# A change to a kernel

A Trainium2 kernel in Tile. Each change is traced through the code before it is run; then its result is given, and at the end why.

## The inputs

From the reference program:

~~~python
kernel_name = 'mk_conv_attn_hybrid_d4_conv_nchw96_1eb0de'
~~~

The reference program's inputs, by name, type and shape:

~~~text
x: float32 [4, 96, 64, 64]
L0_conv_in_norm_g: float32 [96]
L0_conv_in_norm_b: float32 [96]
L0_conv_in_proj_w: float32 [384, 96]
L0_conv_conv_w: float32 [192, 1, 3, 3]
L0_conv_conv_b: float32 [192]
L0_conv_x_proj_w: float32 [4, 38, 192]
L0_conv_dt_w: float32 [4, 192, 6]
L0_conv_dt_b: float32 [4, 192]
L0_conv_A_logs: float32 [768, 16]
L0_conv_Ds: float32 [768]
L0_conv_out_norm_g: float32 [192]
L0_conv_out_norm_b: float32 [192]
L0_conv_out_proj_w: float32 [96, 192]
L1_conv_weight: float32 [96, 96, 3, 3]
L1_conv_bias: float32 [96]
L1_conv_offset_w: float32 [18, 96, 3, 3]
L1_conv_offset_b: float32 [18]
L1_conv_mask_w: float32 [9, 96, 3, 3]
L1_conv_mask_b: float32 [9]
L2_attn_w1: float32 [192, 96]
L2_attn_bn1_gamma: float32 [192]
L2_attn_bn1_beta: float32 [192]
L2_attn_bn1_mean: float32 [192]
L2_attn_bn1_var: float32 [192]
L2_attn_r: float32 [192, 192]
L2_attn_i: float32 [192, 192]
L2_attn_rb: float32 [192]
L2_attn_ib: float32 [192]
L2_attn_w2: float32 [96, 192]
L2_attn_bn2_gamma: float32 [96]
L2_attn_bn2_beta: float32 [96]
L2_attn_bn2_mean: float32 [96]
L2_attn_bn2_var: float32 [96]
L2_ffn_W1: float32 [384, 96]
L2_ffn_b1: float32 [384]
L2_ffn_W2: float32 [96, 384]
L2_ffn_b2: float32 [96]
L3_attn_Wqkv: float32 [96, 288]
L3_attn_bqkv: float32 [288]
L3_attn_Wff: float32 [96, 96]
L3_attn_bff: float32 [96]
L3_ffn_W1: float32 [384, 96]
L3_ffn_b1: float32 [384]
L3_ffn_W2: float32 [96, 384]
L3_ffn_b2: float32 [96]
~~~

## The kernel

This version passes the check below. Parts that the changes do not touch are left out, as marked.

~~~python
from contextlib import ExitStack
import numpy as np
import concourse.bass as bass
import concourse.tile as tile
from concourse import mybir
F32 = mybir.dt.float32
F16 = mybir.dt.float16
BF16 = mybir.dt.bfloat16
F8 = mybir.dt.float8e5
I32 = mybir.dt.int32
U32 = mybir.dt.uint32
AF = mybir.ActivationFunctionType
ALU = mybir.AluOpType
PSUM = bass.MemoryType.PSUM
DRAM = bass.MemoryType.DRAM
B, C, H, W = 4, 96, 64, 64
L = H * W
DI, NS, R, KG = 192, 16, 6, 4
D2 = DI - 128
T = 1024
NT = L // T
CH = 512
NCH = L // CH
NR = CH // W
PW = W + 2
GW = W + 3
GE = GW * GW
D8 = 8
NG = DI // 64
NX = 2 * NS + R + 1
# ... lines 31 to 33 left out
def prepare(x, **w):
# ... lines 35 to 38 left out
    def put(col, v):
        vecs[: v.shape[0], col] = v
# ... lines 41 to 44 left out
    put(V_CBC, np.concatenate([cb[128:], cb[128:]]))
    put(V_OGA, w["L0_conv_out_norm_g"][:128])
    put(V_OGC, w["L0_conv_out_norm_g"][128:])
    put(V_OBA, w["L0_conv_out_norm_b"][:128])
    put(V_OBC, w["L0_conv_out_norm_b"][128:])
    put(V_L1B, w["L1_conv_bias"])
    for q in range(3):
        put(V_F2B1 + q, w["L2_ffn_b1"][q * 128 : (q + 1) * 128])
        put(V_F3B1 + q, w["L3_ffn_b1"][q * 128 : (q + 1) * 128])
    put(V_F2B2, w["L2_ffn_b2"])
    put(V_F3B2, w["L3_ffn_b2"])
    put(V_BFF, w["L3_attn_bff"])
    vecs[NX - 1, V_X1] = 1.0
    wi = w["L0_conv_in_proj_w"].T
    a["w_in"] = c(np.concatenate([wi[:, :128], wi[:, 128:192], wi[:, 128:192], wi[:, 192:]], axis=1))
    cw = w["L0_conv_conv_w"].reshape(DI, 9).T
    a["cw"] = c(np.concatenate([cw, cw[:, 128:]], axis=1))
    xp = w["L0_conv_x_proj_w"]
    xp = np.concatenate([xp[:, R:], xp[:, :R], np.zeros((KG, 1, DI), f)], axis=1).transpose(0, 2, 1)
    a["xp_a"] = c(xp[:, :128].transpose(1, 0, 2))
    a["xp_c"] = c(np.stack([np.concatenate([xp[2 * p, 128:], xp[2 * p + 1, 128:]]) for p in range(2)], axis=1))
    dtw = np.concatenate([w["L0_conv_dt_w"], w["L0_conv_dt_b"][:, :, None]], axis=2)
    a["dtw"] = c(dtw.transpose(2, 0, 1))
    al = w["L0_conv_A_logs"].reshape(KG, DI // D8, D8, NS)
    a["al"] = c(al.transpose(3, 2, 0, 1).reshape(128, KG * DI // D8))
    ds = w["L0_conv_Ds"].reshape(KG, NG, 64).transpose(2, 1, 0)
    a["ds"] = c(np.concatenate([ds, ds]))
    wo = w["L0_conv_out_proj_w"].T
    a["wo_a"] = c(wo[:128])
    a["wo_c"] = c(wo[128:])
    ow = w["L1_conv_offset_w"].reshape(18, C, 9)
    om = np.concatenate([ow[0::2], ow[1::2], w["L1_conv_mask_w"].reshape(9, C, 9)])
    a["wom"] = c(om.transpose(1, 2, 0))
    ob = w["L1_conv_offset_b"]
    put(V_OMB, np.concatenate([ob[0::2], ob[1::2], w["L1_conv_mask_b"]]))
    a["wdc"] = c(w["L1_conv_weight"].reshape(C, C, 9).transpose(1, 2, 0))
    a["vecs"] = vecs
    a["w1"] = c(w["L2_attn_w1"].T)
    a["bn2"] = c(np.stack([w["L2_attn_bn2_" + q] for q in ("gamma", "beta", "mean", "var")]))
    a["bn1"] = c(np.stack([w["L2_attn_bn1_" + q] for q in ("gamma", "beta", "mean", "var")]))
    a["rdid"] = c(np.stack([np.diagonal(w["L2_attn_r"]), np.diagonal(w["L2_attn_i"])]))
    a["rbib"] = c(np.stack([w["L2_attn_rb"], w["L2_attn_ib"]]))
    a["w2"] = c(w["L2_attn_w2"].T.reshape(2, 96, C).transpose(1, 0, 2))
    for n in (2, 3):
        a[f"f{n}w1"] = c(w[f"L{n}_ffn_W1"].T)
        a[f"f{n}w2"] = c(w[f"L{n}_ffn_W2"].T.reshape(3, 128, C).transpose(1, 0, 2))
    wq = np.concatenate([w["L3_attn_Wqkv"], w["L3_attn_bqkv"][None]], axis=0)
    a["wkv"] = c(wq[:, 96:])
    a["wqT"] = c(wq[:, :96].T)
    a["wff"] = c(w["L3_attn_Wff"])
    a["ident"] = np.eye(128, dtype=f)
    grp = np.arange(C) // 3
    a["grp3"] = ((grp[:, None] == grp[None]) / 3.0).astype(f)
    a["cen96"] = (np.eye(96) - 1.0 / 96).astype(f)
    cen = (np.eye(DI) - 1.0 / DI).astype(f)
    a["cen_a"] = c(cen[:128])
    a["cen_c"] = c(cen[128:])
    eye8 = np.eye(8, dtype=f)
    a["selv"] = np.broadcast_to(eye8, (128, 8, 8)).copy()
    a["selb"] = np.broadcast_to(eye8[:, :, None], (8, 8, 128)).copy()
    p = np.arange(128)
    rep = (p[:, None, None] % 32 == 8 * np.arange(4)[None, :, None] + p[None, None] % 8).astype(f)
    a["rep"] = c(rep)
    a["fold"] = c(
        (p[:, None, None] % 8 + 8 * np.arange(4)[None, :, None] == np.arange(32)[None, None]).astype(f)
    )
    yy, xx = np.divmod(np.arange(L).reshape(32, 128).T, W)
    ki, kj = np.divmod(np.arange(9), 3)
    base = np.stack([yy[:, :, None] - 1 + ki, xx[:, :, None] - 1 + kj], axis=1)
    a["base"] = base.reshape(128, 2, 288).astype(f)
    n64 = np.arange(64)
    def complex_matrix(z):
        re = np.concatenate([z.real, z.imag], axis=-1)
        im = np.concatenate([-z.imag, z.real], axis=-1)
        return np.concatenate([re, im], axis=0).astype(f)
    a["dft1"] = complex_matrix(np.exp(-2j * np.pi * np.outer(n64, n64) / 64) / 8)
    kk = n64[:, None] + 64 * n64[None]
    a["dft2"] = complex_matrix(np.exp(-2j * np.pi * n64[:, None, None] * kk[None] / 4096) / 8)
    a["idft1"] = complex_matrix(np.exp(2j * np.pi * np.outer(n64, n64) / 64) / 8)
    z = np.exp(2j * np.pi * n64[:, None, None] * kk[None] / 4096) / 8
    a["idft2"] = np.concatenate([z.real, -z.imag], axis=0).astype(f)
    head = np.arange(96) // 16
    a["heads"] = ((head[:, None] == head[None]) * 0.25).astype(f)
    return a
def cost(pe=0.0, dve=0.0, act=0.0, pool=0.0):
    return pe, dve, act, pool
NOTHING = cost()
SHARE = cost(3.0, 1.6, 3.4, 2.6)
SAVED = 1.5
def pipe(chains, width, every=1):
    chains, active, n = iter(chains), [], 0
    more = True
    while True:
        if more and len(active) < width and (n % every == 0 or not active):
            n = 0
            chain = next(chains, None)
            if chain is None:
                more = False
            else:
                active.append(chain)
        if not active:
            return
        total = NOTHING
        for chain in list(active):
            step = next(chain, None)
            if step is None:
                active.remove(chain)
            else:
                total = tuple(a + b for a, b in zip(total, step))
        n += 1
        yield total
def pause(rounds):
    for _ in range(rounds):
        yield NOTHING
class Net:
    def __init__(self, ctx, tc, ins):
        self.tc, self.nc, self.ins = tc, tc.nc, ins
        nc = self.nc
        self.const = ctx.enter_context(tc.tile_pool(name="const", bufs=1))
        self.dram = ctx.enter_context(tc.tile_pool(name="scratch", bufs=1, space=DRAM))
        self.psum = ctx.enter_context(tc.tile_pool(name="mm", bufs=3, space=PSUM))
        for name in ("vecs", "ident", "cen96", "grp3", "selv", "selb"):
            setattr(self, name, self.load(name, self.const))
        self.selv96 = self.const.tile([128, 8, 8], F32, name="selv96")
        nc.vector.tensor_scalar_mul(self.selv96, self.selv, 1.0 / C)
        self.selv192 = self.const.tile([128, 8, 8], F32, name="selv192")
        nc.vector.tensor_scalar_mul(self.selv192, self.selv, 1.0 / DI)
        self.eps = self.const.tile([128, 1], F32, name="eps")
        nc.vector.memset(self.eps, 1e-5)
        self.one = self.const.tile([128, 1], F32, name="one")
        nc.vector.memset(self.one, 1.0)
        self.exp_and_log()
    def load(self, name, pool, tag=None):
        src = self.ins[name]
        t = pool.tile(list(src.shape), F32, name="w_" + name, tag=tag or "w_" + name)
        self.nc.sync.dma_start(t, src)
        return t
    def vec(self, col, n=128, p0=0):
        return self.vecs[p0 : p0 + n, col : col + 1]
    def mm(self, name, p=128):
        return self.psum.tile([128, CH], F32, name=name, tag="mm")[:p]
    def exp_and_log(self):
        self.nc.scalar.preload_act_table_set("natural_log_exp_and_others")
    def in_program_order(self):
        last = {}
        why = mybir.DependencyInfo(mybir.DependencyClass.NoSync, mybir.DependencyReason.DATA)
        for ins in list(self.nc.cur_bb.bb.instructions):
            if not ins.is_executable:
                continue
            if ins.engine in last:
                self.tc.add_manual_dep(ins, last[ins.engine], why, reason="program order")
            last[ins.engine] = ins.name
    def inv_sqrt_steps(self, out, var, tmp, p):
        nc, eps = self.nc, self.eps[:p]
        nc.scalar.activation(out, var, AF.Ln, bias=eps)
        nc.scalar.activation(out, out, AF.Exp, scale=-0.5)
        nc.scalar.activation(tmp, out, AF.Square)
        yield cost(act=1.8)
        nc.vector.scalar_tensor_tensor(tmp, var, eps, tmp, ALU.add, ALU.mult)
        nc.vector.tensor_scalar(tmp, tmp, -0.5, 1.5, ALU.mult, ALU.add)
        nc.vector.tensor_mul(out, out, tmp)
        yield cost(dve=2.2)
    def inv_sqrt(self, out, var, tmp, p):
        for _ in self.inv_sqrt_steps(out, var, tmp, p):
            pass
    def group_norm_stats(self, x, pool, key, stats):
        nc = self.nc
        st = pool.tile([C, NCH, 6], F32, name=f"gnst{key}", tag="gnst")
        for j in range(NCH):
            nc.vector.bn_stats(st[:, j, :], x[:, j * CH : (j + 1) * CH])
            if j % 2:
                yield cost(dve=1.4)
        mv = pool.tile([C, 2], F32, name=f"gnmv{key}", tag="gnmv")
        nc.vector.bn_aggr(mv, st)
        yield cost(dve=0.4)
        gm = self.mm(f"gnps{key}", C)
        nc.tensor.matmul(gm[:, 0:1], lhsT=self.grp3, rhs=mv[:, 0:1], start=True, stop=True)
        yield cost(pe=0.3)
        ms = pool.tile([C, 2], F32, name=f"gnms{key}", tag="gnms")
        nc.vector.tensor_copy(ms[:, 0:1], gm[:, 0:1])
        dv = pool.tile([C, 2], F32, name=f"gndv{key}", tag="gndv")
        nc.vector.tensor_sub(dv[:, 0:1], mv[:, 0:1], ms[:, 0:1])
        nc.vector.scalar_tensor_tensor(dv[:, 1:2], dv[:, 0:1], dv[:, 0:1], mv[:, 1:2], ALU.mult, ALU.add)
        yield cost(dve=0.8)
        gv = self.mm(f"gnpv{key}", C)
        nc.tensor.matmul(gv[:, 0:1], lhsT=self.grp3, rhs=dv[:, 1:2], start=True, stop=True)
        yield cost(pe=0.3)
        yield from self.inv_sqrt_steps(ms[:, 1:2], gv[:, 0:1], dv[:, 0:1], C)
        stats += [ms[:, 0:1], ms[:, 1:2]]
    def centred(self, x, cen, dst, key, pool, bias=None):
        nc = self.nc
        var = self.mm(f"lnv{key}", NCH)
        def chain(j):
# ... lines 238 to 240 left out
            sq = pool.tile([C, CH], F32, name=f"lnq{key}_{j}", tag="lnq", bufs=2)
# ... lines 242 to 253 left out
        yield from pipe((chain(j) for j in range(NCH)), 2)
        self.rstd = pool.tile([NCH, CH], F32, name=f"lns{key}", tag="lns", bufs=1)
        nw = pool.tile([NCH, CH], F32, name=f"lnw{key}", tag="lnw", bufs=1)
        yield from self.inv_sqrt_steps(self.rstd, var, nw, NCH)
    def spread(self, rstd, j, n, key):
        k = rstd.shape[0]
        pb = self.mm(f"lnb{key}_{j}", n)
        self.nc.tensor.matmul(pb, lhsT=self.selb[:k, j, :n], rhs=rstd, start=True, stop=True)
        return pb
def plain(x):
    return x
class Unit:
    def __init__(self, b, k, step, g, i, q):
        self.b, self.k, self.step, self.g, self.i = b, k, step, g, i
        self.s = i + 4 * q
        self.back = k >= 2
        self.j = NT - 1 - step if self.back else step
        self.n = 8 * g + self.s
        self.key = f"{b}_{k}_{self.j}_{g}_{self.s}"
        self.first_of_block = i == 0 and q == 0
        self.first_of_step = self.first_of_block and g == 0
        self.ts = slice(self.j * T, (self.j + 1) * T)
    def along(self, t):
        return t[:, ::-1] if self.back else t
class Layer0:
    def __init__(self, ctx, net, x1):
        self.net, self.x1 = net, x1
        tc, nc, ins = net.tc, net.nc, net.ins
        wp = ctx.enter_context(tc.tile_pool(name="l0w", bufs=1))
# ... lines 283 to 286 left out
        dsum = wp.tile([128, NG], F32, name="dsum")
        nc.vector.reduce_sum(dsum, self.ds, axis=mybir.AxisListType.X)
        self.skip = wp.tile([128, NG, 128], F32, name="skip")
        for g in range(NG):
            nc.vector.tensor_scalar_mul(self.skip[:, g, :], net.ident, dsum[:, g : g + 1])
        self.wc_d = net.dram.tile([C, 9, 256], F32, name="wc_d")
        self.rep = wp.tile([128, 4, 128], BF16, name="rep16")
        with tc.tile_pool(name="l0prep", bufs=1) as tp:
            nc.vector.tensor_copy(self.rep, net.load("rep", tp))
            w_in = net.load("w_in", tp)
            cw = tp.tile([C, 9, 256], F32, name="cwr")
# ... lines 298 to 301 left out
        self.u_d = [dram.tile([DI, L], F32, name=f"u{b}") for b in range(B)]
        self.z_d = [dram.tile([DI, L], F32, name=f"z{b}") for b in range(B)]
        self.de_d = [dram.tile([KG, DI, L], F32, name=f"de{b}") for b in range(B)]
        self.du_d = [dram.tile([KG, 3, DI, L], BF16, name=f"du{b}") for b in range(B)]
        self.bc_d = [dram.tile([KG, 2 * NS, L], F32, name=f"bcd{b}") for b in range(B)]
        self.y_d = [dram.tile([KG, DI, L], F32, name=f"y{b}") for b in range(B)]
        self.sp = ctx.enter_context(tc.tile_pool(name="l0s", bufs=2))
        self.ps = ctx.enter_context(tc.tile_pool(name="l0q", bufs=1, space=PSUM))
        self.ready, self.summed = set(), set()
    def before(self, b):
        net = self.net
        tc, nc, ins = net.tc, net.nc, net.ins
        with tc.tile_pool(name=f"l0u{b}", bufs=1) as up:
            us = []
            yield from self.inputs(b, up, us)
            with tc.tile_pool(name=f"l0b{b}", bufs=1) as sm:
                xp_a, xp_c = (net.load(q, sm) for q in ("xp_a", "xp_c"))
                dtw = sm.tile([NX, KG, DI], F32, name=f"dtw{b}", tag="dtw", bufs=1)
                nc.sync.dma_start(dtw[2 * NS :], ins["dtw"])
                yield from pause(2)
                order = [(0, j) for j in range(NT)] + [(1, j) for j in reversed(range(NT))]
                xdbl = {}
                def chains():
                    yield self.projected(b, *order[0], us, xp_a, xp_c, sm, xdbl)
                    for n, (pr, j) in enumerate(order):
                        for t in range(3):
                            yield self.steps(b, pr, j, t, us, dtw, sm, xdbl)
                            if t == 0 and n + 1 < len(order):
                                yield self.projected(b, *order[n + 1], us, xp_a, xp_c, sm, xdbl)
                yield from pipe(chains(), 4, every=3)
    def inputs(self, b, up, us):
        net = self.net
        tc, nc, ins = net.tc, net.nc, net.ins
        xa = up.tile([128, L], F32, name=f"xa{b}", tag="xa")
        xc = up.tile([128, L], F32, name=f"xc{b}", tag="xc")
        us += [xa, xa.rearrange("p (h w) -> p w h", w=W), xc]
        with tc.tile_pool(name=f"l0a{b}", bufs=1) as big, tc.tile_pool(name=f"l0i{b}", bufs=2) as sm:
            x = big.tile([C, L], F32, name=f"xg{b}", tag="t1")
            nc.sync.dma_start(x, ins["x"][b])
            wc = big.tile([C, 9, 256], F32, name=f"wc{b}", tag="wc")
            nc.sync.dma_start(wc, self.wc_d)
            wz = big.tile([C, DI], F32, name=f"wz{b}", tag="wz")
            nc.sync.dma_start(wz, ins["w_in"][:, 256:])
            pad = big.tile([C, PW, PW], F32, name=f"pad{b}", tag="pad")
# ... lines 346 to 351 left out
            cen = sm.tile([C, C], F32, name=f"cen{b}", tag="cen", bufs=1)
# ... lines 353 to 356 left out
            bias = sm.tile([C, 1], F32, name=f"cenb{b}", tag="cenb", bufs=1)
            nc.scalar.mul(bias, pb[:, 0:1], -1.0)
            yield cost(pe=0.3, act=0.3)
            def rows(j):
                return pad[:, 1 + j * NR : 1 + (j + 1) * NR, 1 : 1 + W]
            def as_rows(t):
                return t.rearrange("p (h w) -> p h w", w=W)
            yield from net.centred(x, cen, lambda j: (rows(j), as_rows), f"0_{b}", sm, bias)
            rs = net.rstd
            def normed_rows(j):
                pb = net.spread(rs, j, C, f"0_{b}")
                yield cost(pe=0.9)
                nc.vector.tensor_mul(rows(j), rows(j), as_rows(pb))
                yield cost(dve=0.7)
                nc.scalar.activation(
                    rows(j), rows(j), AF.Identity, scale=net.vec(V_ING, C), bias=net.vec(V_INB, C)
                )
                yield cost(act=0.8)
            yield from pipe((normed_rows(j) for j in range(NCH)), 3)
            xct_v = xc.rearrange("p (w h) -> p h w", h=H)
            def convolved(j):
# ... lines 378 to 405 left out
                for g, (c0, n) in enumerate(((0, 128), (128, D2))):
                    pz = net.mm(f"pz{g}_{b}_{j}", n)
                    nc.tensor.matmul(pz, lhsT=wz[:, c0 : c0 + n], rhs=rows(j), start=True, stop=True)
                    zt = sm.tile([128, CH], F32, name=f"zt{g}_{b}_{j}", tag=f"zt{g}")
# ... lines 410 to 419 left out
    def projected(self, b, pr, j, us, xp_a, xp_c, sm, xdbl):
        net = self.net
        nc = net.nc
        for q in range(2):
            k = 2 * pr + q
            xd = sm.tile([NX, T], F32, name=f"xd{b}_{k}_{j}", tag=f"xd{q}", bufs=2)
# ... lines 426 to 442 left out
    def steps(self, b, pr, j, t, us, dtw, sm, xdbl):
# ... lines 444 to 447 left out
        def tile_of(name, bufs):
            return sm.tile([128, T], F32, name=f"{name}{tk}", tag=name, bufs=bufs)
# ... lines 450 to 469 left out
        yield cost(act=3.3)
        nc.vector.tensor_add(rl, rl, lw)
        nc.vector.scalar_tensor_tensor(w1, w1, -1.0, ex, ALU.add, ALU.subtract)
        yield cost(dve=3.2)
        nc.vector.tensor_sub(rl, rl, w1)
        yield cost(dve=1.3)
# ... lines 476 to 485 left out
        yield cost(pool=2.4)
        du = sm.tile([128, 3, T], BF16, name=f"du{tk}", tag="du", bufs=2)
        nc.scalar.copy(du[:, 0, :], ex)
        yield cost(act=1.1)
        nc.gpsimd.tensor_sub(ex, ex, du[:, 0, :])
        yield cost(pool=2.4)
        nc.scalar.copy(du[:, 1, :], ex)
        yield cost(act=1.1)
        nc.vector.tensor_sub(du[:, 2, :], ex, du[:, 1, :])
        yield cost(dve=1.6)
# ... lines 496 to 498 left out
        if t == 2:
            self.ready.add((b, pr, j))
        yield NOTHING
    def scan(self):
        units = [
            Unit(b, k, step, g, i, q)
            for b in range(B)
            for k in (1, 3, 0, 2)
            for step in range(NT)
            for g in range(NG)
            for i in range(4)
            for q in range(2)
        ]
        ahead = 4
        loaded = 0
        for n in range(len(units) + 5):
            while loaded < min(n + ahead + 1, len(units)):
                u = units[loaded]
                while (u.b, u.k // 2, u.j) not in self.ready:
                    yield u.b, False
                self.fetch(u, units[loaded - 1] if loaded else None)
                loaded += 1
            def at(m):
                return units[m] if 0 <= m < len(units) else None
            if n == 0:
                self.decay(at(0))
                self.decay(at(1))
                self.inflow(at(0))
            for stage, m in (
                (self.inflow, n + 1),
                (self.total, n - 3 if n % 2 else -1),
                (self.decay, n + 2),
                (self.keep, n - 1),
                (self.recur, n),
                (self.weigh, n - 1),
            ):
                u = at(m)
                if u is not None:
                    if stage == self.total:
                        self.total(u, units[m + 1])
                    else:
                        stage(u)
            if n % 2 == 0 and at(n - 4) is not None and at(n - 4).i == 3:
                self.settle(at(n - 4))
            if n % 2 == 1 and at(n - 5) is not None and at(n - 5).i == 3:
                self.store(at(n - 5))
            yield at(min(n, len(units) - 1)).b, True
    def fetch(self, u, before):
# ... lines 547 to 550 left out
        if u.first_of_step:
            u.bc = sp.tile([128, 2, T], F32, name=f"bc{u.key}", tag="bc")
            for s in range(2):
                src = self.bc_d[b][k][NS * s : NS * s + NS, ts]
                nc.sync.dma_start(u.bc[:, s, :], src.unsqueeze(1).to_broadcast([NS, D8, T]))
            if u.step == 0:
                u.state = sp.tile([128, DI // D8], F32, name=f"st{u.key}", tag="st")
            else:
                u.state = before.state
        else:
            u.bc, u.state = before.bc, before.state
        if u.first_of_block:
            u.du = []
            for q in range(2):
                t = sp.tile([96, T], BF16, name=f"du{u.key}_{q}", tag=f"du{q}")
                nc.sync.dma_start(t, self.du_d[b][k][:, c0 + 32 * q : c0 + 32 * q + 32, ts])
                u.du.append(t)
            u.add = None
            if k == 0 or u.back:
                u.add = sp.tile([128, CH], F32, name=f"ad{u.key}", tag="ad")
                src = self.y_d[b][k - 2] if u.back else self.u_d[b]
                for h in range(2):
                    nc.sync.dma_start(u.add[64 * h : 64 * h + 64], src[c0 : c0 + 64, halves[h]])
            u.sums = {}
        else:
            u.du, u.add, u.sums = before.du, before.add, before.sums
        u.da = sp.tile([128, T], F32, name=f"da{u.key}", tag="da", bufs=5)
        src = self.de_d[b][k][c0 + D8 * u.s : c0 + D8 * u.s + D8, ts]
        nc.sync.dma_start(u.da, src.unsqueeze(0).to_broadcast([NS, D8, T]))
    def decay(self, u):
        a = u.k * (DI // D8) + u.n
        self.net.nc.scalar.activation(u.da, u.da, AF.Exp, scale=self.al[:, a : a + 1])
    def inflow(self, u):
        db = self.ps.tile([128, 2, CH], F32, name=f"db{u.key}", tag="db", bufs=2)
        for h in range(2):
            self.net.nc.tensor.matmul(
                db[:, h, :],
                lhsT=self.rep[:96, u.s % 4, :],
                rhs=u.du[u.s // 4][:, h * CH : (h + 1) * CH],
                start=True,
                stop=True,
            )
        u.db = db.rearrange("p h t -> p (h t)")
    def recur(self, u):
        nc = self.net.nc
        nc.vector.tensor_mul(u.db, u.db, u.bc[:, 0, :])
        u.hh = self.sp.tile([128, T], F32, name=f"hh{u.key}", tag="hh", bufs=3)
        first = 0.0 if u.step == 0 else u.state[:, u.n : u.n + 1]
        nc.vector.tensor_tensor_scan(
            u.along(u.hh), u.along(u.da), u.along(u.db), first, ALU.mult, ALU.add
        )
    def keep(self, u):
        if u.step < NT - 1:
            last = 0 if u.back else T - 1
            self.net.nc.scalar.copy(u.state[:, u.n : u.n + 1], u.hh[:, last : last + 1])
    def weigh(self, u):
        u.hc = self.sp.tile([128, T], F32, name=f"hc{u.key}", tag="hc", bufs=4)
        self.net.nc.gpsimd.tensor_mul(u.hc, u.hh, u.bc[:, 1, :])
    def total(self, u, v):
        nc = self.net.nc
        if u.i == 0:
            py = u.sums["py"] = self.ps.tile([128, CH], F32, name=f"py{u.key}", tag="py")
            if u.add is not None:
                m = self.net.ident if u.back else self.skip[:, u.g, :]
                for q in range(4):
                    qs = slice(32 * q, 32 * q + 32)
                    nc.tensor.matmul(py[qs], lhsT=m[:, qs], rhs=u.add, start=True, stop=False)
        py = u.sums["py"]
        for q, hc in enumerate((u.hc, v.hc)):
            for h in range(2):
                p0 = 64 * h + 32 * q
                nc.tensor.matmul(
                    py[p0 : p0 + 32],
                    lhsT=self.fold[:, u.i, :],
                    rhs=hc[:, h * CH : (h + 1) * CH],
                    start=u.add is None and u.i == 0,
                    stop=(u.i == 3),
                )
    def settle(self, u):
        u.sums["yb"] = self.sp.tile([128, CH], F32, name=f"yb{u.key}", tag="yb")
        self.net.nc.scalar.copy(u.sums["yb"], u.sums["py"])
    def store(self, u):
        yb = u.sums["yb"]
        c0 = 64 * u.g
        for h in range(2):
            hs = slice(u.j * T + h * CH, u.j * T + (h + 1) * CH)
            self.net.nc.sync.dma_start(self.y_d[u.b][u.k][c0 : c0 + 64, hs], yb[64 * h : 64 * h + 64])
        if u.k == 2 and u.g == NG - 1:
            self.summed.add((u.b, u.j))
    def behind(self, b):
        net = self.net
        tc, nc, ins = net.tc, net.nc, net.ins
        HB = 4
        with tc.tile_pool(name=f"l0o{b}", bufs=1) as big, tc.tile_pool(name=f"l0c{b}", bufs=2) as op:
            cen_a, cen_c, wo_a, wo_c = (net.load(q, big) for q in ("cen_a", "cen_c", "wo_a", "wo_c"))
            yta = big.tile([128, L], F32, name=f"yta{b}", tag="yta")
            nc.sync.dma_start(yta, self.y_d[b][3][:128])
            ytc = big.tile([D2, L], F32, name=f"ytc{b}", tag="ytc")
            nc.sync.dma_start(ytc, self.y_d[b][3][128:])
            yta_v, ytc_v = (t.rearrange("p (w h) -> p h w", h=H) for t in (yta, ytc))
            yield from pause(2)
            for j0 in (HB, 0):
                while not all((b, j * CH // T) in self.summed for j in range(j0, j0 + HB)):
                    yield None
                ca = big.tile([128, HB, CH], F32, name=f"ca{b}_{j0}", tag="ca")
                cc = big.tile([D2, HB, CH], F32, name=f"cc{b}_{j0}", tag="cc")
                var = net.mm(f"va{b}_{j0}", 8)
                key = f"o{b}_{j0}"
                def centred(i):
                    j = j0 + i
                    cs = slice(j * CH, (j + 1) * CH)
                    rs = slice(j * NR, (j + 1) * NR)
                    ya = op.tile([128, CH], F32, name=f"ya{b}_{j}", tag="ya")
                    nc.sync.dma_start(ya, self.y_d[b][2][:128, cs])
                    yc = op.tile([D2, CH], F32, name=f"yc{b}_{j}", tag="yc")
                    nc.sync.dma_start(yc, self.y_d[b][2][128:, cs])
                    yield NOTHING
                    yield NOTHING
                    for y, yt in ((ya, yta_v), (yc, ytc_v)):
                        y = y.rearrange("p (h w) -> p h w", w=W)
                        nc.gpsimd.tensor_add(y, y, yt[:, rs, :])
                    yield cost(pool=2.6)
                    for g, (o, c0, n) in enumerate(((ca, 0, 128), (cc, 128, D2))):
                        pc = net.mm(f"pc{g}{b}_{j}", n)
                        ms = slice(c0, c0 + n)
                        nc.tensor.matmul(pc, lhsT=cen_a[:, ms], rhs=ya, start=True, stop=False)
                        nc.tensor.matmul(pc, lhsT=cen_c[:, ms], rhs=yc, start=False, stop=True)
                        sq = op.tile([128, CH], F32, name=f"sq{g}{b}_{j}", tag="sq")[:n]
                        nc.scalar.activation(sq, pc, AF.Square)
                        nc.scalar.copy(o[:, i, :], pc)
                        yield cost(pe=1.7, act=1.2)
                        nc.tensor.matmul(
                            var,
                            lhsT=net.selv192[:n, i, :],
                            rhs=sq,
                            start=(i == 0 and g == 0),
                            stop=(i == HB - 1 and g == 1),
                        )
                        if g == 1:
                            yield cost(pe=1.6)
                yield from pipe((centred(i) for i in range(HB)), 3, every=2)
                rstd = op.tile([8, CH], F32, name=f"rs{b}_{j0}", tag="rs", bufs=1)
                nw = op.tile([8, CH], F32, name=f"nw{b}_{j0}", tag="nw", bufs=1)
                yield from net.inv_sqrt_steps(rstd, var, nw, 8)
                def gated(i):
                    j = j0 + i
                    cs = slice(j * CH, (j + 1) * CH)
                    za = op.tile([128, CH], F32, name=f"za{b}_{j}", tag="za", bufs=3)
                    nc.sync.dma_start(za, self.z_d[b][:128, cs])
                    zc = op.tile([D2, CH], F32, name=f"zc{b}_{j}", tag="zc", bufs=3)
                    nc.sync.dma_start(zc, self.z_d[b][128:, cs])
                    xr = op.tile([C, CH], F32, name=f"xr{b}_{j}", tag="xr", bufs=4)
                    nc.sync.dma_start(xr, ins["x"][b][:, cs])
                    pb = net.spread(rstd, i, 128, key)
                    yield cost(pe=0.9)
                    parts = ((ca, 128, za, V_OGA, V_OBA), (cc, D2, zc, V_OGC, V_OBC))
                    for o, n, z, vg, vb in parts:
                        nc.vector.tensor_mul(o[:, i, :], o[:, i, :], pb[:n])
                    yield cost(dve=1.4)
                    for o, n, z, vg, vb in parts:
                        o = o[:, i, :]
                        nc.scalar.activation(o, o, AF.Identity, scale=net.vec(vg, n), bias=net.vec(vb, n))
                    yield cost(act=1.6)
                    for o, n, z, vg, vb in parts:
                        nc.gpsimd.tensor_mul(o[:, i, :], o[:, i, :], z)
                    yield cost(pool=2.6)
                    po = net.mm(f"po{b}_{j}", C)
                    nc.tensor.matmul(po, lhsT=wo_a, rhs=ca[:, i, :], start=True, stop=False)
                    nc.tensor.matmul(po, lhsT=wo_c, rhs=cc[:, i, :], start=False, stop=True)
                    yield cost(pe=1.8)
                    xo = op.tile([C, CH], F32, name=f"xo{b}_{j}", tag="xo")
                    nc.vector.tensor_add(xo, po, xr)
                    yield cost(dve=0.7)
                    nc.sync.dma_start(self.x1[b][:, cs], xo)
                    yield NOTHING
                yield from pipe((gated(i) for i in range(HB)), 4, every=2)
class Layer1:
    def __init__(self, ctx, net, x1, x2):
        self.net, self.x1, self.x2 = net, x1, x2
        tc, nc = net.tc, net.nc
        self.tables = [net.dram.tile([GE, 4 * C], F32, name=f"table{q}") for q in range(2)]
        self.views = [t.rearrange("(y x) d -> y x d", x=GW) for t in self.tables]
        with tc.tile_pool(name="l1z", bufs=1) as zp:
            zero = zp.tile([128, 4 * C], F32, name="zero")
            nc.vector.memset(zero, 0.0)
            for v in self.views:
                for lo in (0, GW - 2):
                    for q in range(2):
                        nc.sync.dma_start(v[lo + q], zero[:GW])
                        nc.sync.dma_start(v[:, lo + q], zero[:GW])
    def image(self, b):
        tc = self.net.tc
        with tc.tile_pool(name=f"l1i{b}", bufs=1) as ix:
            idx = ix.tile([128, 288], U32, name=f"idx{b}", tag="idx")
            wt = ix.tile([128, 288, 4], F32, name=f"wt{b}", tag="wt")
            yield from self.before(b, idx, wt)
            yield from self.sample(b, idx, wt)
    def before(self, b, idx, wt):
        net = self.net
        tc, nc = net.tc, net.nc
        with tc.tile_pool(name=f"l1a{b}", bufs=1) as pre:
            x = pre.tile([C, L], F32, name=f"x1_{b}", tag="x")
# ... lines 753 to 755 left out
            pad = pre.tile([C, PW, PW], F32, name=f"pad1_{b}", tag="pad")
# ... lines 757 to 762 left out
            nmr = pre.tile([C, 1], F32, name=f"nmr{b}", tag="nmr")
            nc.vector.scalar_tensor_tensor(nmr, mean, -1.0, rstd, ALU.mult, ALU.mult)
            yield cost(dve=0.2)
            def filled(j):
                cs = slice(j * CH, (j + 1) * CH)
                nc.scalar.activation(x[:, cs], x[:, cs], AF.Identity, scale=rstd, bias=nmr)
                yield cost(act=0.8)
                nc.gpsimd.tensor_copy(
                    pad[:, 1 + j * NR : 1 + (j + 1) * NR, 1 : 1 + W],
                    x[:, cs].rearrange("p (h w) -> p h w", w=W),
                )
                yield cost(pool=0.7)
            yield from pipe((filled(j) for j in range(NCH)), 2)
            pix = pre.tile([128, 32, C], F32, name=f"pix{b}", tag="pix")
            om = pre.tile([128, 32, 27], F32, name=f"om{b}", tag="om")
            def chunk(j):
# ... lines 779 to 791 left out
                oc = pre.tile([27, CH], F32, name=f"oc{b}_{j}", tag="oc", bufs=2)
# ... lines 793 to 812 left out
            def arr(name, n=288, dtype=F32, tag=None):
                return pre.tile([128, n], dtype, name=f"{name}{b}", tag=tag or name)
            def v4(a):
                return a.rearrange("p (s t k) -> p s t k", s=2, k=9)
            mask = arr("mask")
            nc.scalar.activation(mask.rearrange("p (t k) -> p t k", k=9), om[:, :, 18:27], AF.Sigmoid)
# ... lines 819 to 838 left out
            rest = arr("rest", 576, tag="over")
            nc.vector.tensor_scalar(rest, fr, -1.0, 1.0, ALU.mult, ALU.add)
            yield cost(dve=1.7)
            ind = arr("ind")
            nc.vector.scalar_tensor_tensor(ind, low[:, :288], float(GW), low[:, 288:], ALU.mult, ALU.add)
            nc.vector.tensor_scalar_add(idx, ind, float(2 * GW + 2))
            yield cost(dve=1.4)
# ... lines 846 to 851 left out
    def sample(self, b, idx, wt):
        net = self.net
        tc, nc = net.tc, net.nc
        with tc.tile_pool(name=f"l1g{b}", bufs=2) as gp:
            wdc = gp.tile([C, 9, C], F32, name=f"wdc{b}", tag="wdc", bufs=1)
            nc.sync.dma_start(wdc, net.ins["wdc"])
            sts = {}
            def tile_of_pixels(t):
# ... lines 860 to 862 left out
                g = gp.tile([128, 9, 4 * C], F32, name=f"g{key}", tag="g", bufs=3)
# ... lines 864 to 871 left out
                if q == 0:
                    sts[j] = gp.tile([C, 9, 256], F32, name=f"st{b}_{j}", tag="st")
                st = sts[j]
                if q == 1:
                    xr = gp.tile([C, 256], F32, name=f"xr1_{b}_{j}", tag="xr")
# ... lines 877 to 879 left out
                for k0 in (0, 3, 6):
# ... lines 881 to 887 left out
                    s2 = gp.tile([128, 3, C], F32, name=f"s2{key}_{k0}", tag="s2")
# ... lines 889 to 895 left out
                if q == 0:
                    return
                po = net.mm(f"pd{b}_{j}", C)[:, :256]
                for k in range(9):
# ... lines 900 to 902 left out
                xo = gp.tile([C, 256], F32, name=f"xo1_{b}_{j}", tag="xo")
                nc.vector.scalar_tensor_tensor(xo, po, net.vec(V_L1B, C), xr, ALU.add, ALU.add)
                yield cost(dve=0.5)
                nc.sync.dma_start(self.x2[b][:, cs], xo)
                yield NOTHING
            yield from pipe((tile_of_pixels(t) for t in range(4 * NCH)), 4, every=9)
class Fourier:
    def __init__(self, ctx, net):
        tc, nc, ins = net.tc, net.nc, net.ins
        self.net = net
        wp = ctx.enter_context(tc.tile_pool(name="l2w", bufs=1))
        self.dft1, self.idft1 = (net.load(q, wp) for q in ("dft1", "idft1"))
        self.rbib = wp.tile([65, DI], F32, name="rbib")
# ... lines 916 to 918 left out
        self.w1 = wp.tile([C + 1, DI], F32, name="w1e")
        nc.sync.dma_start(self.w1[:C], ins["w1"])
        self.rows = wp.tile([128, DI], F32, name="rows")
        for q in range(2):
            nc.sync.dma_start(self.rows[64 * q : 64 * q + 64], ins["rdid"][q : q + 1].partition_broadcast(64))
        self.w2 = wp.tile([C + 1, 2, C], F32, name="w2e")
        nc.sync.dma_start(self.w2[:C], ins["w2"])
        self.yts = []
        for q in range(2):
            yt = wp.tile([C + 1, 8, 64], F32, name=f"yt{q}")
            nc.vector.memset(yt[C:], 1.0)
            self.yts.append(yt)
        with tc.tile_pool(name="l2prep", bufs=1) as tp:
            bn = tp.tile([C + 1, 4, DI], F32, name="bn1r")
            nc.sync.dma_start(bn, ins["bn1"].partition_broadcast(C + 1))
            sc = tp.tile([C + 1, DI], F32, name="bn1s")
            nw = tp.tile([C + 1, DI], F32, name="bn1w")
# ... lines 936 to 940 left out
            b2 = tp.tile([C + 1, 4, C], F32, name="bn2r")
# ... lines 942 to 966 left out
        yield from pipe((chain(c0) for c0 in range(0, C, 8)), 1)
    def run(self, b, t):
        net = self.net
        tc, nc = net.tc, net.nc
        with tc.tile_pool(name=f"l2b{b}", bufs=1) as big, tc.tile_pool(name=f"l2s{b}", bufs=2) as pool:
            tl = big.tile([C + 1, L], F32, name=f"tl{b}", tag="tl")
            nc.gpsimd.memset(tl[C:], 1.0)
            yield from normed(net, t, tl, f"2_{b}", pool)
            tv = tl.rearrange("c (n1 n2) -> c n1 n2", n2=64)
            for g in range(2):
                yield from self.half(f"{b}_{g}", g, tv, t, pool, big)
    def half(self, key, g, tv, t, pool, big):
# ... lines 979 to 981 left out
        d = big.tile([128, 64, C], F32, name=f"d{key}", tag="fx", bufs=1)
# ... lines 983 to 1001 left out
        yield from pipe((hidden(m) for m in range(0, 64, 4)), 2)
        yield from self.one_matrix(d, self.dft1, f"1_{key}")
        def second(k):
            m2 = pool.tile([128, 4, 128], F32, name=f"m2{key}_{k}", tag="m2", bufs=3)
            nc.sync.dma_start(m2, net.ins["dft2"][:, k : k + 4, :])
            yield NOTHING
            yield NOTHING
            pt = net.mm(f"zp{key}_{k}")[:, : 4 * C].rearrange("p (q c) -> p q c", c=C)
            for q in range(4):
                nc.tensor.matmul(pt[:, q, :], lhsT=m2[:, q, :], rhs=d[:, k + q, :], start=True, stop=True)
            nc.scalar.activation(d[:, k : k + 4, :], pt, AF.Relu)
            yield cost(pe=1.3, act=0.5)
        yield from pipe((second(k) for k in range(0, 64, 4)), 3)
        yield from self.one_matrix(d, self.idft1, f"2_{key}")
        to = t.rearrange("c (n1 n2) -> c n2 n1", n2=64)
        def last(m):
            m2 = pool.tile([128, 8, 64], F32, name=f"i2{key}_{m}", tag="m2", bufs=3)
# ... lines 1019 to 1032 left out
        yield from pipe((last(m) for m in range(0, 64, 8)), 3, every=2)
def normed(net, t, tl, key, pool):
    yield from net.centred(
        t, net.cen96, lambda j: (tl[:C, j * CH : (j + 1) * CH], plain), key, pool
    )
    rs = net.rstd
    def chain(j):
        cs = slice(j * CH, (j + 1) * CH)
        pb = net.spread(rs, j, C, key)
        yield cost(pe=0.9)
        net.nc.vector.tensor_mul(tl[:C, cs], tl[:C, cs], pb)
        yield cost(dve=0.7)
    yield from pipe((chain(j) for j in range(NCH)), 2)
class Ffn:
    def __init__(self, ctx, net, n, b1, b2):
        nc, tc = net.nc, net.tc
        self.net, self.n = net, n
        wp = ctx.enter_context(tc.tile_pool(name=f"f{n}w", bufs=1))
        self.w1 = wp.tile([C, 4 * C], F8, name=f"w1q{n}")
        self.w2 = wp.tile([128, 3, C], F8, name=f"w2q{n}")
        with tc.tile_pool(name=f"f{n}t", bufs=1) as tp:
            nc.vector.tensor_copy(self.w1, net.load(f"f{n}w1", tp), saturate=False)
            nc.vector.tensor_copy(self.w2, net.load(f"f{n}w2", tp), saturate=False)
        q = wp.tile([128, 4], F8, name=f"bq{n}")
        nc.vector.tensor_copy(q[:, 0:3], net.vecs[:, b1 : b1 + 3], saturate=False)
        nc.vector.tensor_copy(q[:, 3:4], net.vecs[:, b2 : b2 + 1], saturate=False)
        self.bias = wp.tile([128, 4], F32, name=f"bias{n}")
        nc.vector.tensor_copy(self.bias, q)
    def run(self, b, t):
        net, n = self.net, self.n
        tc, nc = net.tc, net.nc
        with tc.tile_pool(name=f"fb{n}_{b}", bufs=1) as big, tc.tile_pool(name=f"fs{n}_{b}", bufs=2) as pool:
            tl = big.tile([C, L], F32, name=f"fl{n}_{b}", tag="tl")
            yield from normed(net, t, tl, f"f{n}_{b}", pool)
            def chunk(j):
                cs = slice(j * CH, (j + 1) * CH)
                key = f"f{n}_{b}_{j}"
                xq = pool.tile([C, CH], F8, name=f"xq{key}", tag="xq")
                nc.gpsimd.tensor_copy(xq, tl[:, cs], saturate=False)
                yield cost(pool=0.7)
                h16 = pool.tile([128, 3, CH], F16, name=f"h16{key}", tag="h16")
                h8 = pool.tile([128, 3, CH], F8, name=f"h8{key}", tag="h8")
# ... lines 1075 to 1078 left out
                yield cost(pe=1.6, act=1.8)
                for g in range(3):
                    nc.scalar.activation(h16[:, g], h16[:, g], AF.Relu, bias=self.bias[:, g : g + 1])
                yield cost(act=1.8)
                nc.gpsimd.tensor_copy(h8, h16, saturate=False)
                yield cost(pool=1.5)
                po = net.mm(f"po{key}", C)
                for g in range(3):
                    nc.tensor.matmul(po, lhsT=self.w2[:, g, :], rhs=h8[:, g], start=(g == 0), stop=(g == 2))
                o16 = pool.tile([C, CH], F16, name=f"o16{key}", tag="o16")
                nc.scalar.copy(o16, po)
                nc.scalar.activation(o16, o16, AF.Identity, bias=self.bias[:C, 3:4])
                yield cost(pe=1.6, act=1.2)
                nc.vector.tensor_add(t[:, cs], t[:, cs], o16)
                yield cost(dve=1.0)
            yield from pipe((chunk(j) for j in range(NCH)), 3, every=2)
class LinearAttention:
    def __init__(self, ctx, net):
        self.net = net
        wp = ctx.enter_context(net.tc.tile_pool(name="l3w", bufs=1))
        self.wkv, self.wqT, self.wff, self.heads = (net.load(q, wp) for q in ("wkv", "wqT", "wff", "heads"))
    def run(self, b, t):
        net = self.net
        tc, nc = net.tc, net.nc
        with tc.tile_pool(name=f"l3b{b}", bufs=1) as big, tc.tile_pool(name=f"l3s{b}", bufs=2) as pool:
            tl = big.tile([C + 1, L], F32, name=f"tl3{b}", tag="tl")
            nc.gpsimd.memset(tl[C:], 1.0)
            yield from normed(net, t, tl, f"3_{b}", pool)
            pa = net.mm(f"pa{b}", C)[:, :C]
            def keys_and_values(m):
                pk = net.mm(f"pk{b}_{m}")[:, : 2 * C].rearrange("p (s c) -> p s c", c=C)
                nc.tensor.matmul(pk, lhsT=tl[:, 128 * m : 128 * m + 128], rhs=self.wkv, start=True, stop=True)
                kv = pool.tile([128, 2, C], F32, name=f"kv{b}_{m}", tag="kv", bufs=3)
                nc.scalar.copy(kv, pk)
                yield cost(pe=0.8, act=0.4)
                nc.tensor.matmul(pa, lhsT=kv[:, 1, :], rhs=kv[:, 0, :], start=(m == 0), stop=(m == 31))
                yield cost(pe=0.6)
            yield from pipe((keys_and_values(m) for m in range(32)), 2)
            vk = pool.tile([C, C], F32, name=f"vk{b}", tag="vk")
            nc.vector.tensor_mul(vk, pa, self.heads)
            yield cost(dve=0.3)
            p1 = net.mm(f"p1{b}", C)[:, :C]
            nc.tensor.matmul(p1, lhsT=vk, rhs=self.wff, start=True, stop=True)
            m1 = pool.tile([C, C], F32, name=f"m1{b}", tag="m1")
            nc.scalar.copy(m1, p1)
            yield cost(pe=0.6, act=0.3)
            p2 = net.mm(f"p2{b}", C + 1)[:, :C]
            nc.tensor.matmul(p2, lhsT=self.wqT, rhs=m1, start=True, stop=True)
            m2 = pool.tile([C + 1, C], F32, name=f"m2{b}", tag="m2")
            nc.scalar.copy(m2, p2)
            yield cost(pe=0.6, act=0.3)
            def chunk(j):
                cs = slice(j * CH, (j + 1) * CH)
                po = net.mm(f"p3{b}_{j}", C)
                nc.tensor.matmul(po, lhsT=m2, rhs=tl[:, cs], start=True, stop=True)
                yield cost(pe=0.9)
                nc.vector.scalar_tensor_tensor(t[:, cs], po, net.vec(V_BFF, C), t[:, cs], ALU.add, ALU.add)
                yield cost(dve=0.8)
            yield from pipe((chunk(j) for j in range(NCH)), 2)
class Layers23:
    def __init__(self, ctx, net, x2, out):
        self.net, self.x2, self.out = net, x2, out
        self.ffn2 = Ffn(ctx, net, 2, V_F2B1, V_F2B2)
        self.ffn3 = Ffn(ctx, net, 3, V_F3B1, V_F3B2)
        self.attn = LinearAttention(ctx, net)
        self.fourier = Fourier(ctx, net)
    def image(self, b):
        net = self.net
        with net.tc.tile_pool(name=f"t{b}", bufs=1) as tp:
            t = tp.tile([C, L], F32, name=f"t{b}", tag="t")
            net.nc.sync.dma_start(t, self.x2[b])
            yield from pause(3)
            yield from self.fourier.run(b, t)
            yield from self.ffn2.run(b, t)
            yield from self.attn.run(b, t)
            yield from self.ffn3.run(b, t)
            yield NOTHING
            net.nc.sync.dma_start(self.out[b], t)
def layer0(net, x1):
    net.x1 = x1
def layer1(net, x1, x2):
    net.x2 = x2
def layers23(net, x2, out):
    with ExitStack() as ctx:
        l0 = Layer0(ctx, net, net.x1)
        l1 = Layer1(ctx, net, net.x1, x2)
        l23 = Layers23(ctx, net, x2, out)
        def others():
            yield from l0.before(0)
            for b in range(B):
                if b:
                    yield from l1.image(b - 1)
                if b + 1 < B:
                    yield from l0.before(b + 1)
                if b:
                    yield from l23.image(b - 1)
                yield from l0.behind(b)
            yield from l1.image(B - 1)
            yield from l23.image(B - 1)
        work = others()
        room = [0.0] * 4
        for _, goes in l0.scan():
            if not goes:
                next(work)
                continue
            room = [min(r + s, SAVED * s) for r, s in zip(room, SHARE)]
            while min(room) > 0:
                step = next(work, None)
                if step is None:
                    break
                room = [r - s for r, s in zip(room, step)]
        for _ in work:
            pass
        net.in_program_order()
def kernel(**inputs):
    import concourse.bacc as bacc
    from concourse.bass_utils import run_bass_kernel_spmd
    arrays = {f"in_{n}": v for n, v in prepare(**{n: np.asarray(v) for n, v in inputs.items()}).items()}
    nc = bacc.Bacc("TRN2", target_bir_lowering=False, num_devices=1)
    ins = {
        n[3:]: nc.dram_tensor(n, v.shape, mybir.dt.from_np(v.dtype), kind="ExternalInput").ap()
        for n, v in arrays.items()
    }
    out = nc.dram_tensor("out_0", (B, C, L), F32, kind="ExternalOutput").ap()
    with tile.TileContext(nc) as tc, ExitStack() as ctx:
        net = Net(ctx, tc, ins)
        between = ctx.enter_context(tc.tile_pool(name="between", bufs=1, space=DRAM))
        x1 = between.tile([B, C, L], F32, name="x1")
        x2 = between.tile([B, C, L], F32, name="x2")
        layer0(net, x1)
        layer1(net, x1, x2)
        layers23(net, x2, out)
    r = run_bass_kernel_spmd(nc, [arrays], core_ids=[0])
    return r.results[0]["out_0"].reshape(B, C, H, W)
~~~

## The check

Each version is built for the chip and then run in the instruction-level simulator with its race detector on. The run must end, and the outputs must be finite and agree with the reference within bounds. A version can fail by a data race, a semaphore race, a deadlock, NaN or inf, wrong values, a read of memory that it has not written, or a refusal by the build. The simulator fills memory that was never written with NaN and refuses most reads of bytes that still belong to an earlier tile. Tile gives a tile its slot at its first write; tiles of one tag take their slots in the order in which the code first writes them, while other ready work may be reordered; a deadlock over slots is found when the kernel is built.

## Change 1, to the kernel above

~~~diff
--- before.py
+++ after.py
@@ -129,7 +129,7 @@
 def cost(pe=0.0, dve=0.0, act=0.0, pool=0.0):
     return pe, dve, act, pool
 NOTHING = cost()
-SHARE = cost(3.0, 1.6, 3.4, 2.6)
+SHARE = cost(5.0, 1.9, 4.5, 3.3)
 SAVED = 1.5
 def pipe(chains, width, every=1):
     chains, active, n = iter(chains), [], 0
@@ -1163,21 +1163,30 @@
         l0 = Layer0(ctx, net, net.x1)
         l1 = Layer1(ctx, net, net.x1, x2)
         l23 = Layers23(ctx, net, x2, out)
+        self_n=[0]
+        def mark(x):
+            print('STAGE',x,self_n[0],self_n[0]/384)
+            return iter(())
         def others():
             yield from l0.before(0)
             for b in range(B):
                 if b:
                     yield from l1.image(b - 1)
+                mark('l1done%d'%(b-1))
                 if b + 1 < B:
                     yield from l0.before(b + 1)
+                mark('before%d'%(b+1))
                 if b:
                     yield from l23.image(b - 1)
+                mark('l23done%d'%(b-1))
                 yield from l0.behind(b)
+                mark('behind%d'%b)
             yield from l1.image(B - 1)
             yield from l23.image(B - 1)
         work = others()
         room = [0.0] * 4
         for _, goes in l0.scan():
+            self_n[0]+=bool(goes)
             if not goes:
                 next(work)
                 continue
~~~

### Trace

1. Hunks in order.
   - `SHARE` goes from `(3.0, 1.6, 3.4, 2.6)` to `(5.0, 1.9, 4.5, 3.3)`. It changes how many `others()` steps are emitted beside each scan unit. No tile, tag, shape or bank is named.
   - `self_n=[0]` and `mark(x)` are added: a print and an empty iterator.
   - Four `mark(...)` calls go inside `others()`.
   - `self_n[0]+=bool(goes)` goes into the scan loop.

2. Could the Python additions raise or alter the kernel? `mark` reads `self_n`, bound in `layers23` before `others` starts. `'l1done%d'%(b-1)` formats -1 for b=0. The returned iterator is dropped and no `yield` is added. `self_n[0]+=bool(goes)` adds 0 or 1. They emit no instruction, so only `SHARE` matters.

3. Pacing. `room = min(r + s, SAVED * s)` caps at (7.5, 2.85, 6.75, 4.95). The first unit starts at (5.0, 1.9, 4.5, 3.3), and steps are taken until one entry is at or below 0. A `steps` yield of dve=3.2 leaves -1.3; the next unit gives 0.6 and work resumes. All shares remain positive, so the loop neither spins nor starves.

4. Do slots change? Work tiles come in the same relative order. Scan tiles use `l0s` and `l0q`, separate from tag `mm`. PSUM is `mm` 3 banks, `db` 2 x 2 banks, `py` 1 bank: 8, unchanged. Scan pools open before the work pools, and the work pools nest in one generator. `da` has 5 slots: at n, units up to n+4 are fetched, and unit n-1 was read by `recur` in the previous round. Unchanged.

5. Can the emission-time waits lock? Scan waits on `self.ready` through `next(work)`. `before(b+1)` stands ahead of `behind(b)`, so a `behind(b)` waiting on `summed` has image b+1 ready already. In `behind`, `yield None` breaks the inner loop and scan proceeds. `store` adds (b, j) for k=2, g=2, so the condition is met. No lock.

6. Can work overtake scan data? `behind` loads `self.y_d[b][3]` into `yta` and `ytc` before testing `summed`. Only the later `y_d[b][2]` loads are gated. An image has 4 x 4 x 3 x 8 = 384 units; k order is (1, 3, 0, 2), so k=3 is units 96 to 191, with its last store at about n=196. If `behind(b)` opened before then, the DMA would read unwritten DRAM. Nothing but pacing prevents that.

7. Image 0. Before `behind(0)` stand about 7/8 of `before(0)`'s chains and all of `before(1)`. Each `steps` shows dve 3.2 + 1.3 + 1.6 = 6.1. With 21 + 24 calls that is about 274, and 274 / 1.9 = 144 units. The inputs of image 1 add normalisation and a nine-tap convolution, mostly left out; fp32 work on PE plausibly gives 30 to 40 units. Omitted yields in `steps` and `projected`, plus losses at the cap, add more. About 200 or above is likely, near the limit but not proved.

8. Images 1 and 2. The second half of `behind(b-1)` cannot finish until `summed` holds j=0, just past the image boundary. Then come `l1.image`, `before(b+1)` of some 100 units, and `l23.image`. Reaching `behind(b)` inside 196 units looks unlikely.

9. Image 3 has no `before`. The tail of `behind(2)`, `l1.image(2)` and `l23.image(2)` must fill about 196 units. Sampling handles 32 tiles of 9 x 384 values, index work and offset convolution precede it: roughly 100 units. `l23` has four normalisations, two Ffn runs (act 4.8 x 8 each), 32 attention steps and two Fourier halves: roughly 100 more. The bottleneck alternates, so the cap wastes credit. The costs in `sample`, `chunk`, `half`, `hidden`, `one_matrix` and `last` are left out; the margin is an estimate.

10. Other moved reads. `before` publishes `ready` after its writes, and x1 is read by `l1.image` after `behind` emits all its stores; x2 likewise. `in_program_order` fixes each engine's queue to the new emission order, and Tile places cross-engine waits. The Trainium skill's DMA page requires a completion wait for a dependent DMA, and Tile generates that for any write emitted first.

11. Weighing. The riskiest moved access is the `yta` load of `y_d[b][3]`. It is closed only by the work amount in `others()` ahead of `behind(b)`, tightest for images 0 and 3. Estimates put both slightly beyond the limit. A pass is forecast; the alternative is a read of unwritten scratch.

Verdict before the run: it passes the check (chance of passing: 62 in 100).

### Result

The version produced NaN or inf.

~~~text
NonfiniteError: y0_140 has 131072 nan elements, 25%
~~~

## Trying a fix

Step 6 found it. `y0_140` is likely `y_d[0]`: the `yta` load names 128 x 4096 = 524288 elements, and 131072 is one 1024-column step of `y_d[0][3][:128]`. The new `SHARE` opens `behind(0)` too early. That load needs its own gate on `store`.

~~~diff
--- before.py
+++ after.py
@@ -636,6 +636,6 @@
             hs = slice(u.j * T + h * CH, u.j * T + (h + 1) * CH)
             self.net.nc.sync.dma_start(self.y_d[u.b][u.k][c0 : c0 + 64, hs], yb[64 * h : 64 * h + 64])
-        if u.k == 2 and u.g == NG - 1:
-            self.summed.add((u.b, u.j))
+        if u.g == NG - 1:
+            self.summed.add((u.b, u.k, u.j))
     def behind(self, b):
         net = self.net
@@ -644,4 +644,6 @@
         with tc.tile_pool(name=f"l0o{b}", bufs=1) as big, tc.tile_pool(name=f"l0c{b}", bufs=2) as op:
             cen_a, cen_c, wo_a, wo_c = (net.load(q, big) for q in ("cen_a", "cen_c", "wo_a", "wo_c"))
+            while not all((b, 3, j) in self.summed for j in range(NT)):
+                yield None
             yta = big.tile([128, L], F32, name=f"yta{b}", tag="yta")
             nc.sync.dma_start(yta, self.y_d[b][3][:128])
@@ -651,5 +653,5 @@
             yield from pause(2)
             for j0 in (HB, 0):
-                while not all((b, j * CH // T) in self.summed for j in range(j0, j0 + HB)):
+                while not all((b, 2, j * CH // T) in self.summed for j in range(j0, j0 + HB)):
                     yield None
                 ca = big.tile([128, HB, CH], F32, name=f"ca{b}_{j0}", tag="ca")
~~~

All four k=3 steps are stored before either load is emitted, for every image and whatever the pacing. `yield None` leaves the inner loop, so the scan goes on; `before(b + 1)` already stands ahead, so the scan never waits on this gate for `ready`. No tile, tag or bank is added. The remaining risk is another fault of the denser interleaving that the NaN hid, in part through left-out lines. Chance of passing: 90 in 100.

The patched version passed the check.

The pass confirms the cause: with both `SHARE` and the marks kept, the gate on all four k=3 blocks removed the NaN. It cures the fault in the simulator; the patched version was not run on a chip. It gives up opening `behind` early: work stands still until those stores are emitted. `yta` also waits for rows 128 and up, which only `ytc` needs. The same wait could stand before `yield from l0.behind(b)` in `others`.

## Why change 1 failed

Dependencies are recorded as the code emits instructions, so a read is ordered after a write only if the write was emitted first. The one test of `summed` covered k=2, and for k=3 the smaller `SHARE` protected the passing kernel by pacing alone.

A chip would be harmed too (not run): the load would take whatever the scratch held before the j=0 store. NaN is only the simulator's fill.

The trace in hindsight. Step 6 found the exact access and said "Nothing but pacing prevents that". Step 7 went wrong: 45 calls x 6.1 = 274.5, over 1.9 gives about 144 units, and its own 30 to 40 more makes 174 to 184. That is short of the last k=3 store, at n=195, yet it wrote "About 200 or above is likely" by adding omitted yields and cap losses that it did not count. The same sum with the old 1.6 gives about 172 before any addition, so on these 45 calls alone the change removed some 27 units from a margin already thin. The printed figures leaned towards a failure.

Step 5 tested the `summed` wait only for deadlock, and step 10 relied on writes being emitted first, which step 6 had left open. Step 11 then treated an amount of work as what closes the gap. The failing run did not settle the image 3 suspicion of step 9; the patched version covers it, since the new wait applies to every `b`.

To carry over. When a change alters the pacing between interleaved instruction generators, check that each read of scratch that another generator writes is held by the code, through a gate or a fixed order of emission, until all its writers have been emitted. A read held back only by an estimated amount of work is an open fault.
